# A change to a kernel

A Trainium2 kernel in raw Bass. Each change is traced through the code before it is run; then its result is given, and at the end why.

## The inputs

From the reference program:

~~~python
kernel_name = 'mk_sandwich_d1_jaxref_r8_29403e'
_drawn_inputs = setup_inputs
def setup_inputs(seed: int=0):
    np.random.seed(seed)
    _w = jnp.asarray
    def _L0_attn_setup():
        import jax, jax.numpy as jnp
        import numpy as np
        import math
        B, L, D, H = (32, 64, 512, 32)
        HD = D // H
        key = jax.random.key(seed)
        ks = jax.random.split(key, 9)
        s = 1.0 / math.sqrt(D)
        return {'x': jax.random.normal(ks[0], (B, L, D), jnp.float32), 'Wq': jax.random.normal(ks[1], (D, D), jnp.float32) * s, 'bq': jax.random.normal(ks[2], (D,), jnp.float32) * s, 'Wk': jax.random.normal(ks[3], (D, D), jnp.float32) * s, 'bk': jax.random.normal(ks[4], (D,), jnp.float32) * s, 'Wv': jax.random.normal(ks[5], (D, D), jnp.float32) * s, 'bv': jax.random.normal(ks[6], (D,), jnp.float32) * s, 'Wo': jax.random.normal(ks[7], (D, D), jnp.float32) * s, 'bo': jax.random.normal(ks[8], (D,), jnp.float32) * s}
    _L0_attn_in = _L0_attn_setup()
    def _L0_ffn_setup():
        import jax, jax.numpy as jnp
        import numpy as np
        THRESH_FACTOR = 0.7
        def _bitlinear(x, w, scale):
            w_abs = jnp.abs(w)
            thr = jnp.mean(w_abs) * THRESH_FACTOR
            wq = jnp.sign(w) * (w_abs > thr).astype(w.dtype)
            w_scaled = wq * scale
            return jnp.einsum('bsd,od->bso', x, w_scaled)
        key = jax.random.key(seed)
        k1, k2, k3, k4 = jax.random.split(key, 4)
        dim, hidden = (512, 2048)
        x = jax.random.normal(k1, (2, 256, dim), dtype=jnp.float32)
        gate_w = jax.random.normal(k2, (hidden, dim), dtype=jnp.float32) / np.sqrt(dim)
        up_w = jax.random.normal(k3, (hidden, dim), dtype=jnp.float32) / np.sqrt(dim)
        down_w = jax.random.normal(k4, (dim, hidden), dtype=jnp.float32) / np.sqrt(hidden)
        return {'x': x, 'gate_w': gate_w, 'gate_scale': jnp.ones((hidden, 1), jnp.float32), 'up_w': up_w, 'up_scale': jnp.ones((hidden, 1), jnp.float32), 'down_w': down_w, 'down_scale': jnp.ones((dim, 1), jnp.float32)}
    _L0_ffn_in = _L0_ffn_setup()
    _d = {'L0_attn_x': _L0_attn_in['x'], 'L0_attn_Wq': _L0_attn_in['Wq'], 'L0_attn_bq': _L0_attn_in['bq'], 'L0_attn_Wk': _L0_attn_in['Wk'], 'L0_attn_bk': _L0_attn_in['bk'], 'L0_attn_Wv': _L0_attn_in['Wv'], 'L0_attn_bv': _L0_attn_in['bv'], 'L0_attn_Wo': _L0_attn_in['Wo'], 'L0_attn_bo': _L0_attn_in['bo'], 'L0_ffn_gate_w': _L0_ffn_in['gate_w'], 'L0_ffn_gate_scale': _L0_ffn_in['gate_scale'], 'L0_ffn_up_w': _L0_ffn_in['up_w'], 'L0_ffn_up_scale': _L0_ffn_in['up_scale'], 'L0_ffn_down_w': _L0_ffn_in['down_w'], 'L0_ffn_down_scale': _L0_ffn_in['down_scale']}
    _x0 = _d['L0_attn_x']
    _d['L0_attn_x'] = jax.random.normal(jax.random.fold_in(jax.random.key(seed), 1), (2, 512, 512), dtype=_x0.dtype)
    del _x0
    return _d
def setup_inputs(seed=0):
    import zlib
    import numpy as np
    out = dict(_drawn_inputs(seed))
    spreads = {'L0_ffn_gate_scale': (1.0, 0.2),
     'L0_ffn_up_scale': (1.0, 0.2),
     'L0_ffn_down_scale': (1.0, 0.2)}
    factors = {}
    for name, (base, spread) in spreads.items():
        noise = np.random.default_rng([zlib.crc32(name.encode()), seed]).standard_normal(out[name].shape)
        drawn = base * np.exp(spread * noise) if base else spread * noise
        out[name] = jnp.asarray(drawn.astype(out[name].dtype))
    for name, factor in factors.items():
        out[name] = (out[name] * factor).astype(out[name].dtype)
    return out
~~~

## The kernel

This version passes the check below. Parts that the changes do not touch are left out, as marked.

~~~python
from contextlib import ExitStack
import concourse.bass as bass
from concourse import mybir
F32 = mybir.dt.float32
F32R = mybir.dt.float32r
BF16 = mybir.dt.bfloat16
F16 = mybir.dt.float16
I32 = mybir.dt.int32
ALU = mybir.AluOpType
ACT = mybir.ActivationFunctionType
AX = mybir.AxisListType
P = 128
EPS = 1e-5
MASKED = -1e30
RSQRT_MAGIC = float(0x5F3759DF)
THRESH_FACTOR = 0.7
RUNS = ((0, 0, 3), (0, 1, 2), (0, 2, 1))
def wait(eng, sem, value):
    if isinstance(value, int) and value <= 0:
        return
    eng.wait_ge(sem, value)
def sandwich_block(nc, x, wqT, wkT, wvT, woT, bq, bk, bv, bo, gateT, upT, downT, gate_s, up_s, down_s, out):
    TOK, D = x.shape
    B = 2
    L = TOK // B
    H = 32
    HD = D // H
    KT = D // P
    TT = TOK // P
    LT = L // P
    HID = gateT.shape[2]
    HT = HID // P
    GH = 4
    NG = H // GH * B
    ROWS = sum(n for _, _, n in RUNS) * HD
    MROWS = ROWS + 2
    SLOTS = 4
    q_parts = nc.dram_tensor("q_parts", [H, 3 * HD, TOK], BF16, kind="Internal").ap()
    k_parts = nc.dram_tensor("k_parts", [H, 3 * HD, TOK], BF16, kind="Internal").ap()
    ctx = ExitStack()
    with ctx:
        def sb(name, shape, dt, stack=ctx):
            return stack.enter_context(nc.sbuf_tensor(name, shape, dt))
        def ps(name, shape, dt, stack):
            return stack.enter_context(nc.psum_tensor(name, shape, dt))
        def sem(name):
            return ctx.enter_context(nc.semaphore(name))
# ... lines 48 to 50 left out
        later_keys = sb("later_keys", [P, GH, P], BF16)
        v_sb = sb("v_sb", [P, TT, D], F32)
        gate_t = sb("gate_t", [P, KT, HID], F16)
        up_t = sb("up_t", [P, KT, HID], F16)
        down_t16 = sb("down_t16", [P, HT, D], BF16)
        gs_n = sb("gs_n", [P, HT], F32)
        us_n = sb("us_n", [P, HT], F32)
        def rsqrt_steps(eng, link, var, y, tmp):
            w = tmp[:, 0, :]
            a = tmp[:, 1, :]
            link(eng.tensor_scalar(w, var, EPS, None, ALU.add))
            link(eng.tensor_scalar(a.bitcast(I32), w.bitcast(I32), 1, None, ALU.logical_shift_right))
            link(eng.tensor_scalar(y.bitcast(I32), a.bitcast(I32), -1.0, RSQRT_MAGIC, ALU.mult, ALU.add))
            for _ in range(3):
                link(eng.tensor_tensor(a, y, w, ALU.mult))
                link(eng.scalar_tensor_tensor(out=a, in0=a, scalar=-0.5, in1=y, op0=ALU.mult, op1=ALU.mult))
                link(eng.scalar_tensor_tensor(out=y, in0=a, scalar=1.5, in1=y, op0=ALU.add, op1=ALU.mult))
        ph = ExitStack()
        with ph:
            xs = sb("xs", [P, TT, D], F32, ph)
            xnT = sb("xnT", [P, KT, TOK], F32, ph)
            w_sb = [sb(f"w_{n}", [P, KT, D], F32, ph) for n in "qkv"]
            bq_sb = sb("bq_sb", [P, KT], F32, ph)
            bk_sb = sb("bk_sb", [P, KT], F32, ph)
            bv_sb = sb("bv_sb", [P, D], F32, ph)
            gs_sb = sb("gs_sb", [P, HT], F32, ph)
            us_sb = sb("us_sb", [P, HT], F32, ph)
            stats = sb("stats", [P, TT, 6], F32, ph)
            mv = sb("mv", [P, TT, 2], F32, ph)
            rstd = sb("rstd", [P, TT], F32, ph)
            rtmp = sb("rtmp", [P, 2, LT], F32, ph)
            rest = sb("rest", [P, 2, L], F32, ph)
            PB = 3
            parts = sb("parts", [P, PB, 3, L], BF16, ph)
            CH = 4
            CW = KT * HID // CH
            RAW = 7
            raw = sb("raw", [P, RAW, CW], F32, ph)
            above = sb("above", [P, CW], BF16, ph)
            junk = sb("junk", [P, CW], BF16, ph)
            asum = sb("asum", [P, 3 * CH], F32, ph)
            ones = sb("ones", [P, P], F32, ph)
            tot = sb("tot", [P, 3], F32, ph)
            thr = sb("thr", [P, 3], F32, ph)
            nthr = sb("nthr", [P, 3], F32, ph)
            turned = [ps(f"turned{i}", [P, L], F32, ph) for i in range(2)]
            proj = [ps(f"proj{i}", [P, L], F32, ph) for i in range(4)]
            abs_total = ps("abs_total", [P, CH], F32, ph)
            s_x = [sem(f"x_loaded{t}") for t in range(TT)]
            s_w = [sem(f"w_loaded{n}") for n in "qkv"]
            s_small = sem("small_loaded")
            s_raw = [sem(f"raw_loaded{i}") for i in range(RAW)]
            s_ident = sem("ident_made")
            s_ones = sem("ones_made")
# ... lines 105 to 107 left out
            s_turn = sem("x_turned")
            s_xnT = sem("xnT_copied")
            s_proj = sem("proj_ready")
            s_hi = sem("high_ready")
            s_rest = sem("rest_ready")
            s_mid = sem("mid_ready")
            s_low = sem("low_ready")
            s_vev = sem("v_copied")
            s_parts = [sem(f"parts_stored{i}") for i in range(PB)]
            s_asum = sem("abs_summed")
            s_abst = sem("abs_total_ready")
            s_thr = sem("thr_ready")
            s_above = sem("above_ready")
            s_tern = sem("ternary_ready")
            units = []
            for b in range(B):
                units += [("q", c, b) for c in range(KT)] + [("k", c, b) for c in range(KT)]
                units += [("v", b * LT + t, b) for t in range(LT)]
            qk_units = [u for u in units if u[0] != "v"]
            raw_src = [gateT, upT, downT.rearrange("p (a h) d -> p a (h d)", a=CH)]
            abs_after = {4 + int(1.4 * j): j for j in range(3 * CH)}
            block = ph.enter_context(nc.Block())
            @block.sync
            def _(sp):
                def load_x(t):
                    sp.dma_start(xs[:, t, :], x[t * P:(t + 1) * P, :]).then_inc(s_x[t], 16)
                for t in range(LT):
                    load_x(t)
                sp.dma_start(w_sb[0][:, :, :], wqT).then_inc(s_w[0], 16)
                sp.dma_start(bq_sb[:, :], bq).then_inc(s_small, 16)
                sp.dma_start(bk_sb[:, :], bk).then_inc(s_small, 16)
                sp.dma_start(bv_sb[:, :], bv).then_inc(s_small, 16)
                sp.dma_start(gs_sb[:, :], gate_s).then_inc(s_small, 16)
                sp.dma_start(us_sb[:, :], up_s).then_inc(s_small, 16)
                sp.dma_start(w_sb[1][:, :, :], wkT).then_inc(s_w[1], 16)
                for t in range(LT, TT):
                    load_x(t)
                sp.dma_start(w_sb[2][:, :, :], wvT).then_inc(s_w[2], 16)
                def load_raw(j):
                    wait(sp, s_tern, j - RAW + 1)
                    sp.dma_start(raw[:, j % RAW, :], raw_src[j // CH][:, j % CH, :]).then_inc(s_raw[j % RAW], 16)
                for j in range(RAW):
                    load_raw(j)
                later = list(range(RAW, 3 * CH))
                for n, (kind, c, b) in enumerate(qk_units):
                    sp.wait_ge(s_low, n + 1)
                    for part in range(3):
                        row = HD * (part if kind == "q" else 2 - part)
                        dst = (q_parts if kind == "q" else k_parts)[8 * c:8 * c + 8, row:row + HD, b * L:(b + 1) * L]
                        sp.dma_start(dst, parts[:, n % PB, part, :]).then_inc(s_parts[n % PB], 16)
                    if n >= 7 and later:
                        load_raw(later.pop(0))
                for j in later:
                    load_raw(j)
                for i in range(PB):
                    sp.wait_ge(s_parts[i], 48 * len(qk_units[i::PB]))
            @block.gpsimd
            def _(pool):
                pool.memset(identf[:, :], 0.0).then_inc(s_ident, 1)
                pool.wait_ge(s_ident, 1)
                pool.affine_select(out=identf[:, :], in_=identf[:, :], compare_op=ALU.not_equal, fill=1.0,
                                   base=0, pattern=[[-1, P]], channel_multiplier=1).then_inc(s_ident, 1)
                pool.wait_ge(s_ident, 2)
                pool.tensor_copy(ident16[:, :], identf[:, :]).then_inc(s_ident, 1)
                pool.tensor_copy(identb[:, :], identf[:, :]).then_inc(s_ident, 1)
                pool.memset(ones[:, :], 1.0).then_inc(s_ones, 1)
                pool.memset(later_keys[:, :, :], 0.0).then_inc(s_mask, 1)
                pool.wait_ge(s_mask, 1)
                pool.affine_select(out=later_keys[:, :, :], in_=later_keys[:, :, :], compare_op=ALU.is_ge, fill=MASKED,
                                   base=0, pattern=[[0, GH], [-1, P]], channel_multiplier=1).then_inc(s_mask, 1)
            @block.tensor
            def _(pe):
                pe.wait_ge(s_ident, 2)
                pe.wait_ge(s_ones, 1)
                def turn(t):
                    pe.wait_ge(s_xn, t // LT * LT + t % LT + 1)
                    wait(pe, s_xnT, t - 1)
                    for k in range(KT):
                        mm = pe.transpose(turned[t % 2][:, k * P:(k + 1) * P], xs[:, t, k * P:(k + 1) * P], identf[:, :])
                    mm.then_inc(s_turn, 1)
                def threshold_sum(m):
                    pe.wait_ge(s_asum, CH * (m + 1))
                    wait(pe, s_thr, m)
                    pe.matmul(abs_total[:, :], ones[:, :], asum[:, CH * m:CH * m + CH], start=True, stop=True).then_inc(s_abst, 1)
                sums = {8: 0, 14: 1, 20: 2}
                for t in range(LT):
                    turn(t)
                for n, (kind, c, b) in enumerate(units):
                    if n == 4:
                        for t in range(LT, TT):
                            turn(t)
                    pe.wait_ge(s_w["qkv".index(kind)], 16)
                    pe.wait_ge(s_xnT, LT * (b + 1))
                    before = units[:max(n - 3, 0)]
                    wait(pe, s_rest, sum(u[0] != "v" for u in before))
                    wait(pe, s_vev, sum(u[0] == "v" for u in before))
                    for k in range(KT):
                        if kind == "v":
                            mm = pe.matmul(proj[n % 4][:, :], xnT[:, k, c * P:(c + 1) * P], w_sb[2][:, k, :],
                                           start=k == 0, stop=k == KT - 1)
                        else:
                            w = w_sb["qk".index(kind)]
                            mm = pe.matmul(proj[n % 4][:, :], w[:, k, c * P:(c + 1) * P], xnT[:, k, b * L:(b + 1) * L],
                                           start=k == 0, stop=k == KT - 1)
                    mm.then_inc(s_proj, 1)
                    if n in sums:
                        threshold_sum(sums[n])
            @block.scalar
            def _(act):
                def copy_turned(t):
                    act.wait_ge(s_turn, t + 1)
                    act.activation(xnT[:, :, t * P:(t + 1) * P],
                                   turned[t % 2][:, :].rearrange("p (k t) -> p k t", k=KT), ACT.Identity).then_inc(s_xnT, 1)
                def abs_sum(j):
                    act.wait_ge(s_raw[j % RAW], 16 * (j // RAW + 1))
                    if j:
                        act.wait_ge(s_asum, j)
                    act.activation(junk[:, :], raw[:, j % RAW, :], ACT.Abs, accum_out=asum[:, j:j + 1]).then_inc(s_asum, 1)
                for t in range(LT):
                    copy_turned(t)
                def high_part(n, q, kind, c):
                    act.wait_ge(s_proj, n + 1)
                    wait(act, s_parts[q % PB], 48 * (q // PB))
                    bias = bq_sb if kind == "q" else bk_sb
                    act.activation(parts[:, q % PB, 0, :], proj[n % 4][:, :], ACT.Identity,
                                   bias=bias[:, c:c + 1]).then_inc(s_hi, 1)
                def mid_part(q):
                    act.wait_ge(s_rest, q + 1)
                    act.activation(parts[:, q % PB, 1, :], rest[:, q % 2, :], ACT.Copy).then_inc(s_mid, 1)
                act.wait_ge(s_small, 80)
                q = 0
                for n, (kind, c, b) in enumerate(units):
                    if n == 2:
                        for t in range(LT, TT):
                            copy_turned(t)
                    if kind != "v":
                        high_part(n, q, kind, c)
                        if q:
                            mid_part(q - 1)
                        q += 1
                    if q == len(qk_units) and kind == "v" and c == LT:
                        mid_part(q - 1)
                    if n in abs_after:
                        abs_sum(abs_after[n])
            @block.vector
            def _(dve):
                chain = [0]
                def link(ins):
                    chain[0] += 1
                    ins.then_inc(s_link, 1)
                    dve.wait_ge(s_link, chain[0])
                def norm(b):
                    for t in range(b * LT, (b + 1) * LT):
                        dve.wait_ge(s_x[t], 16)
                        link(dve.bn_stats(stats[:, t, :], xs[:, t, :]))
                        link(dve.bn_aggr(mv[:, t, :], stats[:, t, :]))
                    rsqrt_steps(dve, link, mv[:, b * LT:(b + 1) * LT, 1], rstd[:, b * LT:(b + 1) * LT], rtmp)
                    for t in range(b * LT, (b + 1) * LT):
                        dve.tensor_scalar(xs[:, t, :], xs[:, t, :], mv[:, t, 0:1], rstd[:, t:t + 1],
                                          ALU.subtract, ALU.mult).then_inc(s_xn, 1)
                def threshold(m):
                    dve.wait_ge(s_abst, m + 1)
                    link(dve.tensor_reduce(tot[:, m:m + 1], abs_total[:, :], AX.X, ALU.add))
                    link(dve.tensor_scalar(thr[:, m:m + 1], tot[:, m:m + 1], 1.0 / (P * KT * HID), THRESH_FACTOR,
                                           ALU.mult, ALU.mult))
                    dve.tensor_scalar(nthr[:, m:m + 1], thr[:, m:m + 1], -1.0, None, ALU.mult).then_inc(s_thr, 1)
                    dve.wait_ge(s_thr, m + 1)
                down_v = down_t16[:, :, :].rearrange("p (a h) d -> p a (h d)", a=CH)
                dests = [gate_t, up_t, down_v]
                def ternary(j):
                    m = j // CH
                    wait(dve, s_tern, j)
                    dve.tensor_scalar(above[:, :], raw[:, j % RAW, :], thr[:, m:m + 1], None, ALU.is_gt).then_inc(s_above, 1)
                    dve.wait_ge(s_above, j + 1)
                    dve.scalar_tensor_tensor(out=dests[m][:, j % CH, :], in0=raw[:, j % RAW, :], scalar=nthr[:, m:m + 1],
                                             in1=above[:, :], op0=ALU.is_lt, op1=ALU.subtract).then_inc(s_tern, 1)
                norm(0)
                dve.wait_ge(s_small, 80)
                dve.tensor_scalar(gs_n[:, :], gs_sb[:, :], -1.0, None, ALU.mult)
                dve.tensor_scalar(us_n[:, :], us_sb[:, :], -1.0, None, ALU.mult)
                norm(1)
                work = {8: [("t", 0)], 9: [0], 10: [1], 11: [2], 12: [3], 14: [("t", 1)], 15: [4], 16: [5], 17: [6],
                        18: [7], 20: [("t", 2)], 21: [8], 22: [9], 23: [10, 11]}
                def rest_part(n, q, kind, c):
                    dve.wait_ge(s_hi, q + 1)
                    wait(dve, s_low, q - 1)
                    bias = bq_sb if kind == "q" else bk_sb
                    dve.scalar_tensor_tensor(out=rest[:, q % 2, :], in0=proj[n % 4][:, :], scalar=bias[:, c:c + 1],
                                             in1=parts[:, q % PB, 0, :], op0=ALU.add, op1=ALU.subtract).then_inc(s_rest, 1)
                def low_part(q):
                    dve.wait_ge(s_mid, q + 1)
                    dve.tensor_tensor(parts[:, q % PB, 2, :], rest[:, q % 2, :], parts[:, q % PB, 1, :],
                                      ALU.subtract).then_inc(s_low, 1)
                q = 0
                for n, (kind, c, b) in enumerate(units):
                    if kind == "v":
                        if q == len(qk_units) and c == LT:
                            low_part(q - 1)
                        dve.wait_ge(s_proj, n + 1)
                        dve.tensor_tensor(v_sb[:, c, :], proj[n % 4][:, :], bv_sb[:, :], ALU.add).then_inc(s_vev, 1)
                    else:
                        rest_part(n, q, kind, c)
                        if q:
                            low_part(q - 1)
                        q += 1
                    for w in work.get(n, []):
                        if isinstance(w, tuple):
                            threshold(w[1])
                        else:
                            ternary(w)
        attn = sb("attn", [P, TT, D], F32)
        wo_sb = sb("wo_sb", [P, KT, D], F32)
        bo_sb = sb("bo_sb", [P, D], F32)
        ds_sb = sb("ds_sb", [P, D], F32)
        xr = sb("xr", [P, TT, D], F32)
        c_wo = sem("wo_loaded")
        c_small = sem("small3_loaded")
        c_x = sem("x_reloaded")
        ph = ExitStack()
        with ph:
# ... lines 328 to 362 left out
            F = len(fills)
            BANKS = 3
            done_fills = [sum(f[0] >= LT - k for f in fills) for k in range(LT)]
            def bank_free(at, u):
                last = max((v for v in range(F) if v % BANKS == u % BANKS), default=0)
                return F * at + u - BANKS + 1 if u >= BANKS else F * (at - 1) + last + 1
            U = SLOTS
            def steps(eng, step):
                for s in range(U):
                    step(0, s, s)
                with eng.Fori(1, NG // U) as i:
                    for s in range(U):
                        step(i, s, None)
                for s in range(3):
                    step(NG // U, s, NG + s)
            def has(n, lag):
                return n is None or 0 <= n - lag < NG
            block = ph.enter_context(nc.Block())
            @block.sync
            def _(sp):
                def load(i, s):
                    h0 = 8 * i + 4 * (s % 2)
                    t0 = (s // 2) * L
                    sl = a_load[s]
                    row = 0
                    for q0, k0, n in RUNS:
                        for dst, src, first in ((qs, q_parts, q0), (ks, k_parts, k0)):
                            rows = src[bass.ds(h0, GH), first * HD:(first + n) * HD, t0:t0 + L]
                            sp.dma_start(dst[row:row + n * HD, s, :, :], rows.rearrange("h r t -> r h t")).then_inc(sl, 16)
                        row += n * HD
                def step(i, s, n):
                    if has(n, 0):
                        wait(sp, a_s2, F * (U * i + s - 3))
                        load(i, s)
                    if has(n, 2):
                        m = (s - 2) % U
                        sp.wait_ge(a_nml, U * i + s - 1)
                        for part in range(2):
                            row = qs[ROWS + part:ROWS + part + 1, m, :, :].rearrange("o h (q t) -> o (h q) t", t=P)
                            sp.dma_start(row, nm[:, s % 2, part, :]).then_inc(a_mrow[m], 16)
                    if n == NG + 1:
                        sp.dma_start(wo_sb[:, :, :], woT).then_inc(c_wo, 16)
                        sp.dma_start(bo_sb[:, :], bo).then_inc(c_small, 16)
                        sp.dma_start(ds_sb[:, :], down_s).then_inc(c_small, 16)
                        sp.dma_start(xr[:, :, :], x.rearrange("(t p) d -> p t d", p=P)).then_inc(c_x, 16)
                steps(sp, step)
            @block.gpsimd
            def _(pool):
                pool.memset(vals[:, :, :, :, :], 1.0).then_inc(a_vones, 1)
                pool.wait_ge(a_vones, 1)
                pool.memset(tick_p[:, :], 0.0).then_inc(a_vones, 1)
                pool.wait_ge(a_vones, 2)
                for s in range(SLOTS):
                    pool.memset(ks[ROWS:P, s, :, :], 1.0).then_inc(a_kones, 1)
                    pool.wait_ge(a_kones, s + 1)
                def gather(i, s):
                    h0 = 8 * i + 4 * (s % 2)
                    t0 = (s // 2) * LT
                    pool.tensor_copy(vals[:, s % 2, :, :, 0:HD],
                                     v_sb[:, t0:t0 + LT, bass.ds(h0 * HD, GH * HD)].rearrange("p t (h d) -> p t h d", h=GH)
                                     ).then_inc(a_vals, 1)
                def step(i, s, n):
                    at = U * i + s
                    for k in range(LT):
                        if has(n, 2):
                            wait(pool, a_exp, F * (at - 2) + done_fills[k])
                            if n is None:
                                pool.tensor_tensor(tick_p[:, LT * s + k + 1:LT * s + k + 2], tick_p[:, 0:1], tick_p[:, 0:1], ALU.add)
                            tri = probs[k][:, :, 0:P]
                            pool.affine_select(out=tri, in_=tri, compare_op=ALU.is_ge, fill=0.0, base=0,
                                               pattern=[[0, GH], [1, P]], channel_multiplier=-1).then_inc(a_sel, 1)
                        if k == 0 and has(n, 1):
                            if has(n, 3):
                                wait(pool, a_pv, 4 * (at - 2))
                            if s == 0:
                                gather(i - 1, U - 1)
                            else:
                                gather(i, s - 1)
                steps(pool, step)
            @block.tensor
            def _(pe):
# ... lines 444 to 455 left out
                def shifted(i, s, n, u):
# ... lines 457 to 461 left out
                    if u == 0:
                        pe.wait_ge(a_mrow[sl], 32 * (i + 1) if s >= 2 else 32 * i)
                        if n is not None and n < 2 + SLOTS:
                            pe.wait_ge(a_kones, sl + 1)
# ... lines 466 to 470 left out
                def products(at, par, k):
                    pe.wait_ge(a_sel, 4 * at + k + 1)
                    if k == 0:
                        pe.wait_ge(a_vals, at + 1)
                        wait(pe, a_oev, at)
                    for h in range(GH):
                        mm = pe.matmul(o_ps[2 * HD * h:2 * HD * (h + 1), k * P:L], vals[:, par, k, h, :],
                                       probs[k][:, h, :], start=k == 0, stop=k == LT - 1, skip_group_check=True)
                    mm.then_inc(a_pv, 1)
# ... lines 480 to 505 left out
            def _(act):
                def step(i, s, n):
                    at = U * i + s
                    for u in range(F):
                        if has(n, 2):
                            r, h0, heads = fills[u]
                            k = LT - r
                            act.wait_ge(a_s2, F * (at - 2) + u + 1)
                            wait(act, a_pv, 4 * (at - 3) + k + 1)
                            act.activation(probs[k][:, h0:h0 + heads, :],
                                           s2[u % BANKS][:, 0:heads * r * P].rearrange("p (h t) -> p h t", h=heads),
                                           ACT.Exp, scale=float(HD) ** -0.5).then_inc(a_exp, 1)
                        if u == 3 and has(n, 3):
                            act.wait_ge(a_pv, 4 * (at - 2))
                            wait(act, a_oT, at - 4)
                            act.activation(oT[:, (s - 3) % 2, :], o_ps[:, :], ACT.Copy).then_inc(a_oev, 1)
                        if u == 4 and has(n, 1):
                            act.wait_ge(a_mT, at)
                            if n is None or n >= 3:
                                sl = (s - 3) % U
                                act.wait_ge(a_mrow[sl], 32 * (i + 1) if s >= 3 else 32 * i)
                            act.activation(nm[:, (s - 1) % 2, 0, :], misc[0:GH * LT, 0:P], ACT.Copy,
                                           scale=-1.0).then_inc(a_nmh, 1)
                steps(act, step)
            @block.vector
            def _(dve):
                def step(i, s, n):
                    at = U * i + s
                    maxima = mx[:, s % 2, :].rearrange("p (h q) -> p h q", h=GH)
                    for u in range(F):
                        if has(n, 0):
                            r, h0, heads = fills[u]
                            if u == 0:
                                wait(dve, a_mT, at - 1)
                            dve.wait_ge(a_s1, F * at + u + 1)
                            dve.tensor_reduce(maxima[:, h0:h0 + heads, r - 1],
                                              s1[u % BANKS][:, 0:heads * r * P].rearrange("p (h t) -> p h t", h=heads),
                                              AX.X, ALU.max).then_inc(a_max, 1)
                        if u == 5 and has(n, 1):
                            dve.wait_ge(a_nmh, at)
                            dve.scalar_tensor_tensor(out=nm[:, (s - 1) % 2, 1, :], in0=misc[0:GH * LT, 0:P], scalar=-1.0,
                                                     in1=nm[:, (s - 1) % 2, 0, :], op0=ALU.mult, op1=ALU.subtract).then_inc(a_nml, 1)
                        if u == 9 and has(n, 3):
                            dve.wait_ge(a_oT, at - 2)
                            sums = misc[:, :].rearrange("p (t h e) -> p t h e", t=LT, h=GH)
                            r = rden[:, s % 2, :, :]
                            dve.reciprocal(r, sums[:, :, :, HD]).then_inc(a_den, 1)
                            dve.wait_ge(a_den, at - 2)
                            g, gi = ((s - 3) % U, i if s >= 3 else i - 1)
                            dst = attn[:, (g // 2) * LT:(g // 2 + 1) * LT, bass.ds((8 * gi + 4 * (g % 2)) * HD, GH * HD)]
                            dve.tensor_tensor(dst.rearrange("p t (h d) -> p t h d", h=GH), sums[:, :, :, 0:HD],
                                              r.unsqueeze(3).to_broadcast([P, LT, GH, HD]), ALU.mult).then_inc(a_norm, 1)
                steps(dve, step)
        ph = ExitStack()
        with ph:
            STAGES = TT // 2 + 1
# ... lines 562 to 566 left out
            x2T = sb("x2T", [P, 2, KT, TOK], F16, ph)
            down_t = sb("down_t", [P, HT, D], F32R, ph)
            stats = sb("stats3", [P, STAGES, 4, 6], F32, ph)
            mv = sb("mv3", [P, STAGES, 4, 2], F32, ph)
            rstd = sb("rstd3", [P, STAGES, 4], F32, ph)
            nmr = sb("nmr3", [P, STAGES, 4], F32, ph)
            rtmp = sb("rtmp3", [P, 2, 4], F32, ph)
            statsF = sb("stats4", [P, TT, 6], F32, ph)
            mvF = sb("mv4", [P, TT, 2], F32, ph)
            rstdF = sb("rstd4", [P, TT], F32, ph)
            nmrF = sb("nmr4", [P, TT], F32, ph)
            silu = sb("silu", [P, 2, L], F32, ph)
            hid = sb("hid", [P, 2, L], F32, ph)
            hidH = sb("hidH", [P, 2, L], F32R, ph)
            hidL = sb("hidL", [P, 2, L], F32R, ph)
            c_down = sem("down_widened")
            c_aT = sem("attn_turned")
            c_aTc = sem("attnT_copied")
# ... lines 585 to 612 left out
            def turned_bank(t):
                bank = u_ps[t % 2] if t < LT else y_ps[t - LT]
                return bank[:, :].bitcast(F16).rearrange("p (a k t) -> p a k t", a=2, k=KT)
            def hidden_steps(eng, step):
                for b in range(B):
                    step(b, b * HT, 0, 0, 0)
                    step(b, b * HT + 1, 1, 1, 1)
                    with eng.Fori(1, HT // 2) as i:
                        for a in range(2):
                            step(b, b * HT + 2 * i + a, 2 * i + a, a, None)
                    step(b, (b + 1) * HT, None, 0, HT)
            @block.tensor
            def _(pe):
                def turn_attn(t):
                    wait(pe, c_aTc, t - 1)
                    for k in range(KT):
                        mm = pe.transpose(g_ps[t % 2][:, k * P:(k + 1) * P], attn[:, t, k * P:(k + 1) * P], identf[:, :])
                    mm.then_inc(c_aT, 1)
                def project(t):
                    pe.wait_ge(c_aTc, t + 1)
                    wait(pe, c_y1, t - LT + 1)
                    for k in range(KT):
                        mm = pe.matmul(y_ps[t % LT][:, :], attnT[:, t % 2, k, :], wo_sb[:, k, :], start=k == 0, stop=k == KT - 1)
                    mm.then_inc(c_y, 1)
                def turn_x2(t):
                    pe.wait_ge(c_lo, t + 1)
                    if t < LT:
                        wait(pe, c_x2T, t - 1)
                    else:
                        pe.wait_ge(c_y1, t + 1)
                    for part in range(2):
                        for k in range(KT):
                            mm = pe.transpose(turned_bank(t)[:, part, k, :], xh[:, t % 4, part, k * P:(k + 1) * P], ident16[:, :])
                    mm.then_inc(c_xT, 1)
                pe.wait_ge(c_wo, 16)
                turn_attn(0)
                turn_attn(1)
                for t in range(TT):
                    if t == TT - 2:
                        turn_x2(0)
                        turn_x2(1)
                    project(t)
                    if t + 2 < TT:
                        turn_attn(t + 2)
                turn_x2(2)
                turn_x2(3)
                pe.wait_ge(c_x2T, LT)
                def down(b, n, ht, a, first, last):
                    pe.wait_ge(f_hl, n + 1)
                    if first:
                        wait(pe, f_ys, LT * b)
                    for t in range(LT):
                        for p, part in enumerate((hidH, hidL)):
                            mm = pe.matmul(y_ps[t][:, :], part[:, a, t * P:(t + 1) * P], down_t[:, ht, :],
                                           start=first and p == 0, stop=last and p == 1)
                        if last:
                            mm.then_inc(f_y, 1)
                    if not last:
                        mm.then_inc(f_d, 1)
                def step(b, n, ht, a, k):
                    if ht is not None:
                        for w, banks, ready, free in ((gate_t, g_ps, f_g, f_silu), (up_t, u_ps, f_u, f_h)):
                            wait(pe, free, n - 1)
                            for kt in range(KT):
                                for part in range(2):
                                    mm = pe.matmul(banks[a][:, :], w[:, kt, bass.ds(ht * P, P)],
                                                   x2T[:, part, kt, b * L:(b + 1) * L],
                                                   start=kt == 0 and part == 0, stop=kt == KT - 1 and part == 1)
                            mm.then_inc(ready, 1)
                    if b == 0 and k == 1:
                        for t in range(LT, TT):
                            turn_x2(t)
                        pe.wait_ge(c_x2T, TT)
                        pe.wait_ge(c_down, HT)
                    if k != 0:
                        down(b, n - 1, HT - 1 if ht is None else ht - 1, 1 - a, k == 1, k == HT)
                hidden_steps(pe, step)
            @block.scalar
            def _(act):
                def copy_attnT(t):
                    act.wait_ge(c_aT, t + 1)
                    wait(act, c_y, t - 1)
                    act.activation(attnT[:, t % 2, :, :], g_ps[t % 2][:, :].rearrange("p (k t) -> p k t", k=KT),
                                   ACT.Copy).then_inc(c_aTc, 1)
                def copy_x2T(t):
                    act.wait_ge(c_xT, t + 1)
                    act.activation(x2T[:, :, :, t * P:(t + 1) * P], turned_bank(t), ACT.Copy).then_inc(c_x2T, 1)
                def norms(p):
                    act.wait_ge(c_r, p + 1)
                    for i, t in enumerate(range(2 * p, min(2 * p + 2, TT))):
                        act.activation(y1[:, t % LT, :], y1[:, t % LT, :], ACT.Identity, bias=nmr[:, p, i:i + 1],
                                       scale=rstd[:, p, i:i + 1]).then_inc(c_n1, 1)
                    for i, t in enumerate(range(max(2 * p - 2, 0), 2 * p)):
                        wait(act, c_lo, t - 1)
                        act.activation(x2[:, t % 2, :], xr[:, t, :], ACT.Identity, bias=nmr[:, p, 2 + i:3 + i],
                                       scale=rstd[:, p, 2 + i:3 + i]).then_inc(c_n2, 1)
                        act.wait_ge(c_n2, t + 1)
                        wait(act, c_xT, t - 3)
                        act.activation(xh[:, t % 4, 0, :], x2[:, t % 2, :], ACT.Copy).then_inc(c_hi, 1)
                for t in range(LT):
                    copy_attnT(t)
                for p in range(STAGES):
                    norms(p)
                    if p < 2:
                        copy_attnT(LT + 2 * p)
                        copy_attnT(LT + 2 * p + 1)
                    if p in (1, 2):
                        copy_x2T(2 * p - 2)
                        copy_x2T(2 * p - 1)
                def step(b, n, ht, a, k):
                    if b == 0 and k == 1:
                        for t in range(LT, TT):
                            copy_x2T(t)
                    if ht is not None:
                        act.wait_ge(f_g, n + 1)
                        wait(act, f_h, n - 1)
                        act.activation(silu[:, a, :], g_ps[a][:, :], ACT.Silu, scale=gs_n[:, bass.ds(ht, 1)]).then_inc(f_silu, 1)
                        act.wait_ge(f_h, n + 1)
                        wait(act, f_d, n - 1 - b)
                        if b and k in (0, 1):
                            act.wait_ge(f_y, LT * b)
                        act.activation(hidH[:, a, :], hid[:, a, :], ACT.Copy).then_inc(f_hh, 1)
                    if b and k == 1:
                        norm(0)
                def norm(b):
                    act.wait_ge(f_r, b + 1)
                    for t in range(LT):
                        act.activation(y1[:, t, :], y1[:, t, :], ACT.Identity, bias=nmrF[:, b * LT + t:b * LT + t + 1],
                                       scale=rstdF[:, b * LT + t:b * LT + t + 1]).then_inc(f_n, 1)
                hidden_steps(act, step)
                norm(1)
            @block.vector
            def _(dve):
                chain = [0]
                def link(ins):
                    chain[0] += 1
                    ins.then_inc(f_link, 1)
                    dve.wait_ge(f_link, chain[0])
                def mark(ins):
                    chain[0] += 1
                    ins.then_inc(f_link, 1)
                def settle():
                    dve.wait_ge(f_link, chain[0])
                def rstd_of(var, mean, r, m, tmp, done):
                    rsqrt_steps(dve, link, var, r, tmp)
                    dve.scalar_tensor_tensor(out=m, in0=mean, scalar=-1.0, in1=r, op0=ALU.mult, op1=ALU.mult).then_inc(done, 1)
                def norms(p):
                    new = range(2 * p, min(2 * p + 2, TT))
                    old = range(max(2 * p - 2, 0), 2 * p)
                    for t in old:
                        dve.wait_ge(c_n1, t + 1)
                        dve.tensor_tensor(xr[:, t, :], xr[:, t, :], y1[:, t % LT, :], ALU.add).then_inc(c_x1, 1)
                    for i, t in enumerate(old):
                        dve.wait_ge(c_x1, t + 1)
                        mark(dve.bn_stats(stats[:, p, 2 + i, :], xr[:, t, :]))
                    for i, t in enumerate(new):
                        dve.wait_ge(c_y, t + 1)
                        wait(dve, c_x1, t - LT + 1)
                        dve.tensor_tensor(y1[:, t % LT, :], y_ps[t % LT][:, :], bo_sb[:, :], ALU.add).then_inc(c_y1, 1)
                        dve.wait_ge(c_y1, t + 1)
                        mark(dve.bn_stats(stats[:, p, i, :], y1[:, t % LT, :]))
                    slots = slice(0 if new else 2, 4 if old else 2)
                    settle()
                    for i in range(slots.start, slots.stop):
                        mark(dve.bn_aggr(mv[:, p, i, :], stats[:, p, i, :]))
                    settle()
                    rstd_of(mv[:, p, slots, 1], mv[:, p, slots, 0], rstd[:, p, slots], nmr[:, p, slots],
                            rtmp[:, :, slots], c_r)
                dve.wait_ge(c_small, 32)
                link(dve.tensor_scalar(ds_n[:, :], ds_sb[:, :], -1.0, None, ALU.mult))
                dve.wait_ge(c_x, 16)
                for p in range(STAGES):
                    norms(p)
                def finish(b):
                    ts = slice(b * LT, (b + 1) * LT)
                    for t in range(LT):
                        dve.wait_ge(f_y, b * LT + t + 1)
                        wait(dve, f_o, (b - 1) * LT + t + 1)
                        dve.tensor_tensor(y1[:, t, :], y_ps[t][:, :], ds_n[:, :], ALU.mult).then_inc(f_ys, 1)
                        dve.wait_ge(f_ys, b * LT + t + 1)
                        mark(dve.bn_stats(statsF[:, b * LT + t, :], y1[:, t, :]))
                    settle()
                    for t in range(LT):
# ... lines 796 to 798 left out
                def add(b):
                    for t in range(LT):
                        dve.wait_ge(f_n, b * LT + t + 1)
                        dve.tensor_tensor(xr[:, b * LT + t, :], xr[:, b * LT + t, :], y1[:, t, :], ALU.add).then_inc(f_o, 1)
                def step(b, n, ht, a, k):
                    if ht is not None:
                        dve.wait_ge(f_u, n + 1)
                        dve.wait_ge(f_silu, n + 1)
                        wait(dve, f_hl, n - 1)
                        dve.scalar_tensor_tensor(out=hid[:, a, :], in0=u_ps[a][:, :], scalar=us_n[:, bass.ds(ht, 1)],
                                                 in1=silu[:, a, :], op0=ALU.mult, op1=ALU.mult).then_inc(f_h, 1)
                        dve.wait_ge(f_hh, n + 1)
                        dve.tensor_tensor(hidL[:, a, :], hid[:, a, :], hidH[:, a, :].bitcast(F32), ALU.subtract).then_inc(f_hl, 1)
                    if k == HT:
                        finish(b)
                    if b and k == 1:
                        add(0)
                hidden_steps(dve, step)
                add(1)
            @block.gpsimd
            def _(pool):
                def widen(h):
                    pool.tensor_copy(down_t[:, h, :], down_t16[:, h, :]).then_inc(c_down, 1)
                widened = 2
                for h in range(widened):
                    widen(h)
                for t in range(TT):
                    pool.wait_ge(c_hi, t + 1)
                    wait(pool, c_xT, t - 3)
                    pool.tensor_tensor(xh[:, t % 4, 1, :], x2[:, t % 2, :], xh[:, t % 4, 0, :], ALU.subtract).then_inc(c_lo, 1)
                    upto = 2 + (HT - 2) * (t + 1) // TT
                    for h in range(widened, upto):
                        widen(h)
                    widened = upto
            @block.sync
            def _(sp):
                for t in range(TT):
                    sp.wait_ge(f_o, t + 1)
                    sp.dma_start(out[t * P:(t + 1) * P, :], xr[:, t, :]).then_inc(f_st, 16)
                sp.wait_ge(f_st, 16 * TT)
def kernel(L0_attn_x, L0_attn_Wq, L0_attn_bq, L0_attn_Wk, L0_attn_bk, L0_attn_Wv, L0_attn_bv, L0_attn_Wo, L0_attn_bo,
           L0_ffn_gate_w, L0_ffn_gate_scale, L0_ffn_up_w, L0_ffn_up_scale, L0_ffn_down_w, L0_ffn_down_scale):
    import numpy as np
    import concourse.bacc as bacc
    from concourse.bass_utils import run_bass_kernel_spmd
    D = L0_attn_x.shape[-1]
    def turned(w):
        wt = np.asarray(w).T
        return np.ascontiguousarray(wt.reshape(-1, P, wt.shape[1]).transpose(1, 0, 2))
    def columns(v):
        return np.ascontiguousarray(np.asarray(v).reshape(-1, P).T)
    def spread(v):
        return np.ascontiguousarray(np.broadcast_to(np.asarray(v).reshape(1, -1), (P, v.size)))
# ... lines 852 to 859 left out
    args = [nc.dram_tensor(f"in_{n}", a.shape, mybir.dt.from_np(a.dtype), kind="ExternalInput").ap() for n, a in arrays.items()]
    out = nc.dram_tensor("out_0", arrays["x"].shape, F32, kind="ExternalOutput").ap()
# ... lines 862 to 865 left out
~~~

## The check

Each version is built for the chip and then run in the instruction-level simulator with its race detector on. The run must end, and the outputs must be finite and agree with the reference within bounds. A version can fail by a data race, a semaphore race, a deadlock, NaN or inf, wrong values, a read of memory that it has not written, or a refusal by the build. The simulator fills memory that was never written with NaN and refuses most reads of bytes that still belong to an earlier tile.

## Change 1, to the kernel above

~~~diff
--- before.py
+++ after.py
@@ -86,7 +86,7 @@
             CW = KT * HID // CH
             RAW = 7
             raw = sb("raw", [P, RAW, CW], F32, ph)
-            above = sb("above", [P, CW], BF16, ph)
+            above = sb("above", [P, 2, CW], BF16, ph)
             junk = sb("junk", [P, CW], BF16, ph)
             asum = sb("asum", [P, 3 * CH], F32, ph)
             ones = sb("ones", [P, P], F32, ph)
@@ -117,7 +117,8 @@
             s_asum = sem("abs_summed")
             s_abst = sem("abs_total_ready")
             s_thr = sem("thr_ready")
-            s_above = sem("above_ready")
+            s_above = sem("above_ready_even")
+            s_above_p = sem("above_ready_odd")
             s_tern = sem("ternary_ready")
             units = []
             for b in range(B):
@@ -125,7 +126,7 @@
                 units += [("v", b * LT + t, b) for t in range(LT)]
             qk_units = [u for u in units if u[0] != "v"]
             raw_src = [gateT, upT, downT.rearrange("p (a h) d -> p a (h d)", a=CH)]
-            abs_after = {4 + int(1.4 * j): j for j in range(3 * CH)}
+            abs_after = {n: j for j, n in enumerate((1, 2, 3, 4, 5, 6, 7, 9, 10, 11, 12, 14))}
             block = ph.enter_context(nc.Block())
             @block.sync
             def _(sp):
@@ -148,17 +149,17 @@
                     sp.dma_start(raw[:, j % RAW, :], raw_src[j // CH][:, j % CH, :]).then_inc(s_raw[j % RAW], 16)
                 for j in range(RAW):
                     load_raw(j)
-                later = list(range(RAW, 3 * CH))
                 for n, (kind, c, b) in enumerate(qk_units):
                     sp.wait_ge(s_low, n + 1)
                     for part in range(3):
                         row = HD * (part if kind == "q" else 2 - part)
                         dst = (q_parts if kind == "q" else k_parts)[8 * c:8 * c + 8, row:row + HD, b * L:(b + 1) * L]
                         sp.dma_start(dst, parts[:, n % PB, part, :]).then_inc(s_parts[n % PB], 16)
-                    if n >= 7 and later:
-                        load_raw(later.pop(0))
-                for j in later:
-                    load_raw(j)
+                    if n == 6:
+                        load_raw(RAW)
+                    if n == 7:
+                        for j in range(RAW + 1, 3 * CH):
+                            load_raw(j)
                 for i in range(PB):
                     sp.wait_ge(s_parts[i], 48 * len(qk_units[i::PB]))
             @block.gpsimd
@@ -175,6 +176,11 @@
                 pool.wait_ge(s_mask, 1)
                 pool.affine_select(out=later_keys[:, :, :], in_=later_keys[:, :, :], compare_op=ALU.is_ge, fill=MASKED,
                                    base=0, pattern=[[0, GH], [-1, P]], channel_multiplier=1).then_inc(s_mask, 1)
+                for j in range(1, 3 * CH, 2):
+                    m = j // CH
+                    pool.wait_ge(s_thr, m + 1)
+                    wait(pool, s_tern, j - 1)
+                    pool.tensor_scalar(above[:, 1, :], raw[:, j % RAW, :], thr[:, m:m + 1], None, ALU.is_gt).then_inc(s_above_p, 1)
             @block.tensor
             def _(pe):
                 pe.wait_ge(s_ident, 2)
@@ -189,7 +195,7 @@
                     pe.wait_ge(s_asum, CH * (m + 1))
                     wait(pe, s_thr, m)
                     pe.matmul(abs_total[:, :], ones[:, :], asum[:, CH * m:CH * m + CH], start=True, stop=True).then_inc(s_abst, 1)
-                sums = {8: 0, 14: 1, 20: 2}
+                sums = {6: 0, 11: 1, 16: 2}
                 for t in range(LT):
                     turn(t)
                 for n, (kind, c, b) in enumerate(units):
@@ -242,10 +248,10 @@
                             copy_turned(t)
                     if kind != "v":
                         high_part(n, q, kind, c)
-                        if q:
+                        if units[n - 1][0] != "v" and q:
                             mid_part(q - 1)
                         q += 1
-                    if q == len(qk_units) and kind == "v" and c == LT:
+                    elif c % LT == 0:
                         mid_part(q - 1)
                     if n in abs_after:
                         abs_sum(abs_after[n])
@@ -276,18 +282,21 @@
                 dests = [gate_t, up_t, down_v]
                 def ternary(j):
                     m = j // CH
-                    wait(dve, s_tern, j)
-                    dve.tensor_scalar(above[:, :], raw[:, j % RAW, :], thr[:, m:m + 1], None, ALU.is_gt).then_inc(s_above, 1)
-                    dve.wait_ge(s_above, j + 1)
+                    if j % 2:
+                        dve.wait_ge(s_above_p, j // 2 + 1)
+                    else:
+                        wait(dve, s_tern, j - 1)
+                        dve.tensor_scalar(above[:, 0, :], raw[:, j % RAW, :], thr[:, m:m + 1], None, ALU.is_gt).then_inc(s_above, 1)
+                        dve.wait_ge(s_above, j // 2 + 1)
                     dve.scalar_tensor_tensor(out=dests[m][:, j % CH, :], in0=raw[:, j % RAW, :], scalar=nthr[:, m:m + 1],
-                                             in1=above[:, :], op0=ALU.is_lt, op1=ALU.subtract).then_inc(s_tern, 1)
+                                             in1=above[:, j % 2, :], op0=ALU.is_lt, op1=ALU.subtract).then_inc(s_tern, 1)
                 norm(0)
                 dve.wait_ge(s_small, 80)
                 dve.tensor_scalar(gs_n[:, :], gs_sb[:, :], -1.0, None, ALU.mult)
                 dve.tensor_scalar(us_n[:, :], us_sb[:, :], -1.0, None, ALU.mult)
                 norm(1)
-                work = {8: [("t", 0)], 9: [0], 10: [1], 11: [2], 12: [3], 14: [("t", 1)], 15: [4], 16: [5], 17: [6],
-                        18: [7], 20: [("t", 2)], 21: [8], 22: [9], 23: [10, 11]}
+                work = {6: [("t", 0)], 7: [0], 8: [1], 9: [2], 10: [3], 12: [("t", 1), 4], 13: [5], 14: [6], 15: [7],
+                        17: [("t", 2), 8], 18: [9], 19: [10], 20: [11]}
                 def rest_part(n, q, kind, c):
                     dve.wait_ge(s_hi, q + 1)
                     wait(dve, s_low, q - 1)
@@ -301,13 +310,13 @@
                 q = 0
                 for n, (kind, c, b) in enumerate(units):
                     if kind == "v":
-                        if q == len(qk_units) and c == LT:
+                        if c % LT == 0:
                             low_part(q - 1)
                         dve.wait_ge(s_proj, n + 1)
                         dve.tensor_tensor(v_sb[:, c, :], proj[n % 4][:, :], bv_sb[:, :], ALU.add).then_inc(s_vev, 1)
                     else:
                         rest_part(n, q, kind, c)
-                        if q:
+                        if units[n - 1][0] != "v" and q:
                             low_part(q - 1)
                         q += 1
                     for w in work.get(n, []):
@@ -683,7 +692,7 @@
                         for t in range(LT, TT):
                             turn_x2(t)
                         pe.wait_ge(c_x2T, TT)
-                        pe.wait_ge(c_down, HT)
+                        pe.wait_ge(c_down, HT // 4)
                     if k != 0:
                         down(b, n - 1, HT - 1 if ht is None else ht - 1, 1 - a, k == 1, k == HT)
                 hidden_steps(pe, step)
@@ -780,6 +789,8 @@
                             rtmp[:, :, slots], c_r)
                 dve.wait_ge(c_small, 32)
                 link(dve.tensor_scalar(ds_n[:, :], ds_sb[:, :], -1.0, None, ALU.mult))
+                for h in range(0, HT, 4):
+                    dve.tensor_copy(down_t[:, h:h + 4, :], down_t16[:, h:h + 4, :]).then_inc(c_down, 1)
                 dve.wait_ge(c_x, 16)
                 for p in range(STAGES):
                     norms(p)
@@ -817,19 +828,10 @@
                 add(1)
             @block.gpsimd
             def _(pool):
-                def widen(h):
-                    pool.tensor_copy(down_t[:, h, :], down_t16[:, h, :]).then_inc(c_down, 1)
-                widened = 2
-                for h in range(widened):
-                    widen(h)
                 for t in range(TT):
                     pool.wait_ge(c_hi, t + 1)
                     wait(pool, c_xT, t - 3)
                     pool.tensor_tensor(xh[:, t % 4, 1, :], x2[:, t % 2, :], xh[:, t % 4, 0, :], ALU.subtract).then_inc(c_lo, 1)
-                    upto = 2 + (HT - 2) * (t + 1) // TT
-                    for h in range(widened, upto):
-                        widen(h)
-                    widened = upto
             @block.sync
             def _(sp):
                 for t in range(TT):
~~~

### Trace

1. The hunks in order.
- `above` becomes `[P, 2, CW]`, half 0 for even j and half 1 for odd j.
- `s_above` is renamed and `s_above_p` is added.
- `abs_after` moves the twelve absolute sums to units 1 to 7, 9 to 12 and 14.
- Sync issues `load_raw(7)` after part store 6 and loads 8 to 11 after store 7.
- GpSimd gains a loop over odd j that writes `above[:, 1, :]`.
- `sums` moves to units 6, 11 and 16.
- `mid_part` and `low_part` of the last q/k unit of each batch move to the first v unit.
- `ternary` is split by parity, and `work` is re-timed.
- `c_down` now reaches `HT // 4`. The widening leaves GpSimd for four VectorE copies.

2. Space. `CW = 4*2048/4 = 2048`, so `above` grows from 4096 to 8192 bytes per partition.
- Outer buffers: `later_keys` 1024, `v_sb` 16384, the three ternary weights 49152, `gs_n` and `us_n` 128. Lines 48 to 50 are left out; at their used widths the identities take about 512+256+256. Sum 67712.
- Phase 1: `xs`, `xnT` and `w_sb` 57344; small inputs and statistics 2528; `rest` 4096; `parts` 9216; `raw` 57344; `above` 8192; `junk` 4096; `asum`, `ones` and the totals 596. Sum 143412.
- Total 211124. The Trainium skill's SBUF page gives about 208 KiB usable, 212992 bytes. About 1.8 KiB remains, and rounding the small tensors to 32 bytes costs about a hundred bytes. It fits, narrowly.

3. Legality. `pool.tensor_scalar(above[:, 1, :], raw[...], thr[:, m:m + 1], None, ALU.is_gt)` touches only SBUF, with an fp32 pointer scalar. The ban on GpSimd touching PSUM is not involved, since `thr` is SBUF. The new VectorE copy reads BF16 `down_t16` and writes F32R `down_t`; VectorE already writes F32R in `hidL`. Shapes are `[128, 4, 512]` on both sides. No forbidden operand appears.

4. Unit numbering: 0–3 q, 4–7 k, 8–11 v, 12–15 q, 16–19 k, 20–23 v. Is each middle and low part produced exactly once? At n=0, `units[-1]` is v, so nothing runs. n=1 to 7 give 0 to 6; n=8 (`c % LT == 0`) gives 7. n=12 follows a v and skips; n=13 to 19 give 8 to 14; n=20 (c=4) gives 15. Both engines use the same condition, so `s_mid` and `s_low` count to 16 in order.

5. Do `rest` and `parts` stay protected? `rest_part(8)` waits `s_low >= 7`, meaning low 6 has finished with `rest[:, 0]`. `high_part(8)` waits `s_parts[2] >= 96`, the stores of q=2 and q=5. The early low 7 only advances these conditions. PE at n=12 waits rest 8 and v copies 1, which frees bank 0 from unit 8.

6. First threshold. PE after unit 6 waits `s_asum >= 4`; sum 3 runs at ScalarE n=4, on raw buffers loaded without a tern wait. VectorE at n=6 waits `s_abst >= 1`, which is PE's own sum after unit 6. Ternary 0 runs at n=7. No cycle here.

7. Does the blocking Sync order starve anything? `load_raw(7)` needs `s_tern >= 1`. VectorE n=7 first needs `s_hi >= 8`, whose `high_part(7)` needs stores q=1 and 4, already issued, and `mid_part(6)`, also at ScalarE n=7. So ternary 0 proceeds. Store 7 needs low 7 at VectorE n=8, fed by `mid_part(7)` at ScalarE n=8, ahead of `abs_sum(7)` at n=9. Loads 8, 9 and 10 need `s_tern` 2, 3, 4: ternaries 1, 2, 3 at n=8, 9, 10. Load 11 needs 5: ternary 4 at n=12.

8. Second threshold. PE after unit 11 waits `s_asum >= 8`, sum 7 at ScalarE n=9, and `s_thr >= 1`. Sums 8 and 9 at n=10 and 11 need only ternaries 1 and 2. ScalarE n=12 issues `high_part(8)` before `abs_sum(10)`, and load 10 depends on ternary 3 at n=10. VectorE n=12 then runs threshold 1 and ternary 4, releasing load 11.

9. While Sync holds load 11, are part stores needed? `high_part(9)` needs stores 0, 3, 6 and `high_part(10)` needs 1, 4, 7; all precede that load. `high_part(11)` needs store 8, issued after load 11, which needs VectorE n=12 only, and low 8 at n=13. Sum 11 at ScalarE n=14 needs load 11. PE after unit 16 needs `s_asum >= 12` and `s_thr >= 2`. VectorE meets threshold 2 at n=17. The queue advances throughout.

10. Parity handshake. Odd j=1: GpSimd waits `s_thr >= 1` and no tern; VectorE waits `s_above_p >= 1`. j=5: GpSimd needs `s_thr >= 2` and `s_tern >= 4`, the value after ternary 3; VectorE waits for 3. j=11: `s_thr >= 3`, `s_tern >= 10`, VectorE waits for 6. Ternary j-2 was the previous reader of half 1 and makes `s_tern` j-1, so the overwrite is ordered. Even j=10 waits `s_tern >= 9` and then `s_above >= 6`; six even writes supply it. Each semaphore has one incrementing engine.

11. Does GpSimd read loaded `raw` and a written `thr`? Sums in the group waited `s_raw`; `s_asum`, PE, `s_abst` and VectorE lead to `s_thr`. The `thr` write is linked before `nthr` raises `s_thr`, so both are covered.

12. Could a reload overwrite `raw` under the GpSimd read? Load 8 overwrites slot 1 after `s_tern >= 2`. Ternary 1 reaches that only after `s_above_p >= 1`, so the GpSimd read is finished as well as the VectorE read. Load 10 and slot 3 follow the same rule with 4 and 2.

13. `abs_total`: PE's sum m waits `s_thr >= m`, after VectorE's linked reduction. The new units keep that wait, so matmul and read of that bank stay apart. `asum` columns for different m are disjoint.

14. Widening. h = 0, 4, 8, 12 gives four increments; PE waits 4. Slices cover 16 rows. The copies wait for nothing within phase 3, and `down_t16` was finished in phase 1's block. GpSimd keeps its `c_hi` and `c_xT` waits. Left out in whole or in part: finish, kernel, scores, shifted and PE's phase 2 step; no printed line of these names a changed semaphore.

15. The riskiest access is GpSimd's `raw` read against the Sync reload, closed by `dve.wait_ge(s_above_p, j // 2 + 1)` before `s_tern`. The tight space total fits. No fault remains, so the forecast is a pass.

Verdict before the run: it passes the check (chance of passing: 88 in 100).

### Result

The version passed the check.

## Why change 1 passed

A near version deadlocked:

~~~text
DeadlockException: Deadlock detected!
simulate(): machine quiescent with 5 timeline(s) still parked — deadlock:
  Core 0: DVE waits for ACT, ACT waits for SP, SP waits for DVE.
  The program has branches, so an instruction said to be still to come may never run.
  Core 0: DVE is stuck at I-714 (EventSemaphore, just before kernel.py:304): high_ready (Sem127) is 8 and must be >= 9. ACT I-504 (Activation, kernel.py:238) would add 1, but comes 5 instructions after I-497, where ACT is stuck; 7 more instructions would add to it.
[cut]
~~~

From that version to this one:

~~~diff
--- before.py
+++ after.py
@@ -249,8 +249,8 @@
                     if kind != "v":
                         high_part(n, q, kind, c)
-                        if q:
+                        if units[n - 1][0] != "v" and q:
                             mid_part(q - 1)
                         q += 1
-                    if q == len(qk_units) and kind == "v" and c == LT:
+                    elif c % LT == 0:
                         mid_part(q - 1)
                     if n in abs_after:
@@ -311,5 +311,5 @@
                 for n, (kind, c, b) in enumerate(units):
                     if kind == "v":
-                        if q == len(qk_units) and c == LT:
+                        if c % LT == 0:
                             low_part(q - 1)
                         dve.wait_ge(s_proj, n + 1)
@@ -317,5 +317,5 @@
                     else:
                         rest_part(n, q, kind, c)
-                        if q:
+                        if units[n - 1][0] != "v" and q:
                             low_part(q - 1)
                         q += 1
~~~

The weak place is the Sync queue. Loads 8 to 11 stand behind part store 7, which starts with `sp.wait_ge(s_low, n + 1)`, here `s_low >= 8`. ScalarE needs load 8 at unit 10, where `abs_after` places `abs_sum(8)`. So middle and low part 7 must be finished without anything ScalarE issues after unit 10.

In the passing version, `elif c % LT == 0:` runs `mid_part(7)` at ScalarE unit 8, and `if c % LT == 0:` runs `low_part(7)` at VectorE unit 8. Store 7 and load 8 then follow, with `s_tern >= 2` supplied by ternary 1, also at unit 8.

The near version left both parts until unit 12, after `high_part(8)` and `rest_part(8)`. ScalarE stops before `high_part(8)`, likely at `abs_sum(8)` waiting for load 8; the printed message does not name that wait. Sync then holds at store 7. VectorE is stuck, as printed, with `high_ready` at 8 needing 9: that is `rest_part(8)`, one call ahead of `low_part(7)`. The missing increment is ScalarE's own `high_part(8)`. The message gives the same ring: DVE waits for ACT, ACT for SP, SP for DVE.

The deciding rule is from the code: each engine's waits are met in program order, so a later increment cannot release an earlier wait.

On a chip. No chip run of this version is shown, and a pass in the simulator leaves that open.

The trace in hindsight. The forecast was right. Step 7 decided it: "Store 7 needs low 7 at VectorE n=8, fed by `mid_part(7)` at ScalarE n=8". Step 4 supplied the placement.

Step 8 is false in "Sums 8 and 9 at n=10 and 11 need only ternaries 1 and 2": loads 8 and 9 also stand behind store 7's `s_low >= 8`, the wait the near version could not meet. Step 14 is false in "The copies wait for nothing within phase 3": they follow `dve.wait_ge(c_small, 32)` and a linked instruction. Step 1 is false in "of each batch move to the first v unit": the parts of the last unit of batch 1 already ran at unit 20 through `q == len(qk_units)` and `c == LT`, so only part 7 of batch 0 moved.

Step 2 guessed the identity sizes from left-out lines 48 to 50; its other sums recount. The pass settles the space doubt for the build.

To carry over. When loads share an in-order queue with stores and sums are moved earlier, check for each load that the stores ahead of it depend on nothing the load's consumer engine issues after its wait.
